# A change to a kernel

A Trainium2 kernel in raw Bass. Each change is traced through the code before it is run; then its result is given, and at the end why.

## The inputs

From the reference program:

~~~python
kernel_name = 'mk_decoder_postln_d1_seqx_r4_bd1d26'
~~~

The reference program's inputs, by name, type and shape:

~~~text
x: float32 [16, 256, 256]
ctx_1024: float32 [16, 256, 256]
L0_attn_wq: float32 [256, 256]
L0_attn_bq: float32 [256]
L0_attn_wk: float32 [256, 256]
L0_attn_bk: float32 [256]
L0_attn_wv: float32 [256, 256]
L0_attn_bv: float32 [256]
L0_attn_wo: float32 [256, 256]
L0_attn_bo: float32 [256]
L0_attn_w1: float32 [16, 256]
L0_attn_b1: float32 [256]
L0_attn_w2: float32 [256, 16]
L0_attn_b2: float32 [16]
L0_attn_hadamard: float32 [8, 8]
L0_attn_rot: float32 [16, 8, 3]
L0_xattn_wq1: float32 [16, 16, 16]
L0_xattn_wk1: float32 [16, 16, 16]
L0_xattn_wq2: float32 [16, 16, 16]
L0_xattn_wk2: float32 [16, 16, 16]
L0_xattn_wv: float32 [16, 16, 16]
L0_xattn_wo: float32 [256, 256]
L0_xattn_gain: float32 []
L0_ffn_router_w: float32 [256, 4]
L0_ffn_router_b: float32 [4]
L0_ffn_load_balancer: float32 [4]
L0_ffn_sw_w1: float32 [256, 1024]
L0_ffn_sw_w3: float32 [256, 1024]
L0_ffn_sw_w2: float32 [1024, 256]
L0_ffn_me_eq_w: float32 [256, 256]
L0_ffn_me_eq_b: float32 [256]
L0_ffn_me_wv: float32 [256, 256]
L0_ffn_me_bv: float32 [256]
L0_ffn_me_wo: float32 [256, 256]
L0_ffn_me_bo: float32 [256]
L0_ffn_me_c1w: float32 [256, 512]
L0_ffn_me_c1b: float32 [512]
L0_ffn_me_c2w: float32 [512, 256]
L0_ffn_me_c2b: float32 [256]
L0_ffn_ce_syn_w: float32 [256, 256]
L0_ffn_ce_syn_b: float32 [256]
L0_ffn_ce_wv: float32 [256, 256]
L0_ffn_ce_bv: float32 [256]
L0_ffn_ce_wo: float32 [256, 256]
L0_ffn_ce_bo: float32 [256]
L0_ffn_ce_n1g: float32 [256]
L0_ffn_ce_n1b: float32 [256]
L0_ffn_ce_f1w: float32 [256, 512]
L0_ffn_ce_f1b: float32 [512]
L0_ffn_ce_f2w: float32 [512, 256]
L0_ffn_ce_f2b: float32 [256]
L0_ffn_ce_n2g: float32 [256]
L0_ffn_ce_n2b: float32 [256]
L0_ffn_ce_gen_w: float32 [256, 256]
L0_ffn_ce_gen_b: float32 [256]
L0_ffn_ml_w1: float32 [256, 1024]
L0_ffn_ml_b1: float32 [1024]
L0_ffn_ml_w2: float32 [1024, 256]
L0_ffn_ml_b2: float32 [256]
~~~

## The kernel

This version passes the check below. Parts that the changes do not touch are left out, as marked.

~~~python
from contextlib import ExitStack
from concourse import mybir
F32 = mybir.dt.float32
F32R = mybir.dt.float32r
ALU = mybir.AluOpType
ACT = mybir.ActivationFunctionType
AX = mybir.AxisListType
NP = 8
TOK = 512
EPS = 1e-5
SPARE = 163840
TWO_PI = 6.283185307179586
CONST = {}
def const_columns():
    at = 0
# ... lines 16 to 24 left out
        self.at = {}
    def wait_ge(self, sem, count):
        if count > self.at.get(sem.name, 0):
            self.e.wait_ge(sem, count)
            self.at[sem.name] = count
# ... lines 30 to 50 left out
class Place:
    def __init__(self, M, at):
        self.M, self.at = M, at
    def __call__(self, name, shape, dt=F32):
        size = 4
        for n in shape[1:]:
            size *= n
        with ExitStack() as here:
            if self.at:
                self.M.sbt(here, f"below_{name}", [128, self.at // 4])
            t = self.M.sbt(here, name, shape, dt)
        self.at += (size + 31) // 32 * 32
        return t
def due(step, first, every, count):
    k, r = divmod(step - first, every)
    return k if r == 0 and 0 <= k < count else None
def f32(ap):
    return ap.bitcast(F32)
def mm(e, o, l, r, start, stop):
    return e.matmul(o, l, r, start=start, stop=stop, skip_group_check=True)
def mm3(e, o, lh, ll, rh, rl, first, last):
    mm(e, o, lh, rh, first, False)
    mm(e, o, lh, rl, False, False)
    return mm(e, o, ll, rh, False, last)
def dma(e, o, i, sem):
    e.dma_start(o, i).then_inc(sem, 16)
class Mem:
    def __init__(self, nc, ctx, a, out):
        self.nc, self.ctx, self.a, self.out = nc, ctx, a, out
        self.PP = [ctx.enter_context(nc.psum_tensor(f"ps{i}", [128, 2, 512], F32)) for i in range(4)]
        self.P = [self.PP[i // 2][:, i % 2, :] for i in range(8)]
# ... lines 82 to 86 left out
        self.cols = Place(self, 41472)("cols", [128, 20])
        self.BC = Place(self, 46272)("BC", [128, 3, 256])
        self.Wme = Place(self, 4096)("W_me", [128, 2, 2, 512], F32R)
        self.Wce = Place(self, SPARE)("W_ce", [128, 2, 2, 260], F32R)
# ... lines 91 to 102 left out
        at, n = CONST[name]
# ... lines 104 to 114 left out
def phase_a(M):
    nc, a, P, PP, X1, C, ident, nhalf = M.nc, M.a, M.P, M.PP, M.X1, M.C, M.ident, M.nhalf
    NIT = 2 * NP
    NJ = 4 * NIT
    put = Place(M, 0)
# ... lines 120 to 123 left out
    QS1 = Place(M, SPARE)("QS1", [128, 2, 3, TOK], F32R)
# ... lines 125 to 162 left out
    M.spare = SPARE
# ... lines 164 to 230 left out
    def sync(e, first, step):
# ... lines 232 to 236 left out
        def stack(n, c):
            i = n % 3
            w.wait_ge(dve_qs, 4 * n + 2 * c + 2)
            w.wait_ge(pe_w1, 16 * (n - 2))
            w.wait_ge(pool_hi, 2 * n + c + 1)
            for h in range(8):
                dma(e, f32(ST[i][64 * c:64 * c + 48, h, :]), f32(tile(n)[16 * h:16 * h + 16, c, :, :]), d_st[i][c])
# ... lines 244 to 264 left out
        for c in range(2):
            stack(1, c)
        for J in PERIODS:
# ... lines 268 to 289 left out
            if pr is not None:
                stack(*pr)
# ... lines 292 to 297 left out
    def tensor(e, first, step):
# ... lines 299 to 309 left out
        def means(m, free):
# ... lines 311 to 313 left out
            for c in range(2):
                for k in range(2):
                    t = mm(e, P[6][:, 4 * c:4 * c + 4], wvo[:, 0, k, 128 * c:128 * c + 128], XS[:, k, :], c == 0 and k == 0, k == 1)
            t.then_inc(pe_mv, 1)
            return dve_mm, 2 * m + 1
        def means2(m, free):
            w.wait_ge(dve_mm, 2 * m + 2)
            w.wait_ge(*free)
            for k in range(2):
                for b in range(4):
                    t = mm(e, P[6][32 * b:32 * b + 32, 0:256], MM[:, k, b, :], wvo[:, 1, k, :], k == 0, k == 1)
            t.then_inc(pe_mb, 1)
            return dve_mb, m + 1
        def w1(s):
# ... lines 328 to 336 left out
            for c in range(2):
                t = mm(e, P[2 * b + c][:, :], w1s[64 * c:64 * c + 48, 128 * half:128 * half + 128], ST[n % 3][64 * c:64 * c + 48, q, :], True, True)
            t.then_inc(pe_w1, 1)
        def w2(j, free):
# ... lines 341 to 343 left out
            for half in range(2):
                for k in range(4):
                    t = mm(e, P[6][32 * k:32 * k + 32, :], w2p[:, half, :], H1[(4 * j + 2 * half + k // 2) % 8][:, k % 2, :], half == 0, half == 1)
            t.then_inc(pe_w2, 1)
            return dve_ee, j + 1
        def combine_pairs(n, free):
# ... lines 350 to 355 left out
            for g in range(4):
                o = P[7][32 * g:32 * g + 32, :]
                if p < 4:
                    mm(e, o, cs[:, 0, 4 * g + p, :], EE[:, g, :], True, False)
                else:
                    t = mm(e, o, C[:, at:at + 32], EE[:, g, :], True, True)
            if p < 4:
                for half in range(2):
                    for g in range(4):
                        t = mm(e, P[7][32 * g:32 * g + 32, 256 * half:256 * half + 256], cs[:, 1, 4 * g + p, :],
# ... lines 366 to 368 left out
        def norms(n, free):
            w.wait_ge(act_sq, n + 1)
            w.wait_ge(*free)
            for b in range(2):
                t = mm(e, P[7][32 * b:32 * b + 16, 0:256], M.const("hones"), SQ[:, 256 * b:256 * b + 256], True, True)
            t.then_inc(pe_qq, 1)
            return (dve_sm, n // 2 + 1) if n % 2 else (dve_km, n // 2 + 1)
        def attend(p):
# ... lines 377 to 380 left out
            for v in range(2):
                for u in range(2):
                    r = 64 * (p % 2) + 32 * u
                    t = mm(e, P[6 + u][:, 256 * v:256 * v + 256], TA[r:r + 32, 128 * v:128 * v + 128], MB[r:r + 32, :], v == 0, True)
# ... lines 385 to 392 left out
        for h in range(2):
            mm(e, P[4][:, 32 * h:32 * h + 32], w2T[:, 0, 128 * h:128 * h + 128], hri[:, 0, 0:32], h == 0, False)
            mm(e, P[4][:, 32 * h:32 * h + 32], w2T[:, 1, 128 * h:128 * h + 128], hri[:, 1, 0:32], False, True)
        mm(e, P[5][:, 0:1], hri[:, 0, :], b2c[:, 0:1], True, False)
        mm(e, P[5][:, 0:1], hri[:, 1, :], b2c[:, 1:2], False, True).then_inc(pe_fold, 1)
# ... lines 398 to 469 left out
    def vector(e, first, step):
        w = Passed(e)
        seq = Chain(w, dve_seq)
        def split_x(p, k):
# ... lines 474 to 477 left out
            elif k == 1:
                w.wait_ge(dve_x, 2 * p + 1)
                e.tensor_tensor(XH[p % 2][:, :, 1, :], XT[:, :, :], f32(XH[p % 2][:, :, 0, :]), ALU.subtract).then_inc(dve_x, 1)
            else:
# ... lines 482 to 484 left out
                e.tensor_reduce(XS[:, :, q:q + 2], XT[:, :, :].rearrange("q c (b t) -> q c b t", b=2), AX.X, ALU.add).then_inc(dve_xs, 1)
        def attended(p):
            w.wait_ge(pe_att, p + 1)
            w.wait_ge(d_xm, 16 * (p + 1))
            for u in range(2):
                x1 = X1[:, 4 * p + 2 * u:4 * p + 2 * u + 2, :]
                e.tensor_tensor(x1, P[6 + u][:, :].rearrange("q (v n) -> q v n", v=2), XM[:, 2 * u:2 * u + 2, :], ALU.add).then_inc(dve_x1, 1)
        def project(n, c, b):
# ... lines 493 to 498 left out
            e.tensor_scalar(QS[:, c, 0, :], P[b][:, :], bias, None, ALU.add).then_inc(dve_qs, 1)
            w.wait_ge(dve_qs, 4 * n + 2 * c + 1)
            e.scalar_tensor_tensor(out=QS[:, c, 1, :], in0=P[b][:, :], scalar=bias, in1=f32(QS[:, c, 0, :]),
                                   op0=ALU.add, op1=ALU.subtract).then_inc(dve_qs, 1)
        def angles():
            w.wait_ge(d_rot, 16)
            e.tensor_scalar(ang[:, 0, :], rot[:, :], 0.5, TWO_PI / 4, ALU.mult, ALU.add)
# ... lines 506 to 513 left out
            seq.done(e.scalar_tensor_tensor(out=ang[:, :, :], in0=angf[:, :, :], scalar=-TWO_PI, in1=ang[:, :, :], op0=ALU.mult, op1=ALU.add))
            for sign, op in ((-1.0, ALU.is_gt), (1.0, ALU.is_lt)):
# ... lines 516 to 518 left out
                seq.done(e.tensor_tensor(ang[:, :, :], ang[:, :, :], neg[:, :, :], ALU.add))
# ... lines 520 to 538 left out
        e.scalar_tensor_tensor(out=w1s[:, :], in0=f32(w1h[:, :]), scalar=lom[:, 0:1], in1=w1r[:, :], op0=ALU.mult, op1=ALU.add).then_inc(dve_w1s, 1)
# ... lines 540 to 554 left out
        for J in PERIODS:
            for j in ((J - 2,) if J < NJ else (J - 2, J - 1) if J == NJ else ()):
# ... lines 557 to 560 left out
                e.tensor_scalar(EE[:, j % 4, :], P[6][:, :], b2p[:, 0:1], None, ALU.add).then_inc(dve_ee, 1)
# ... lines 562 to 565 left out
            if m is not None:
                w.wait_ge(pe_mv, m + 1)
                e.tensor_scalar(MV[:, 0, :], P[6][:, 0:4], 1.0 / 256, bqk[:, 2, 0:1], ALU.mult, ALU.add)
                e.tensor_scalar(MV[:, 1, :], P[6][:, 4:8], 1.0 / 256, bqk[:, 2, 1:2], ALU.mult, ALU.add).then_inc(dve_mm, 1)
# ... lines 570 to 589 left out
            if m is not None:
# ... lines 591 to 593 left out
                e.tensor_tensor(MB[:, :], P[6][:, 0:256], BO[:, :], ALU.add).then_inc(dve_mb, 1)
# ... lines 595 to 636 left out
    def gpsimd(e, first, step):
# ... lines 638 to 649 left out
        for J in PERIODS:
# ... lines 651 to 654 left out
            if p is not None:
# ... lines 656 to 658 left out
                one.done(e.tensor_scalar(RS[:, :], AG[:, :, 1], EPS, None, ALU.add), pool_seq)
# ... lines 660 to 665 left out
    ends = {"xs": (dve_xs, NP), "stack": [(d_st[0][c], 128 * 5) for c in range(2)], "nrm": dve_nrm, "w1": pe_w1, "w2": (pe_w2, NJ),
# ... lines 667 to 669 left out
NU = 4 * NP
NB = 2 * NP
NS = 8 * NU
LAST_STEP = NS + 51
def phase_b(M, a_end):
    nc, a, P, PP, X1, ident, nhalf = M.nc, M.a, M.P, M.PP, M.X1, M.ident, M.nhalf
    put = Place(M, 0)
# ... lines 677 to 690 left out
    PR = put("PR", [128, 2, 16, 16])
    OC = put("OC", [128, 2, 8, 16])
    OQ = put("OQ", [128, 16, 16])
    VT = [VT0, put("VT1", [128, 4, 16, 32])]
    ones = put("ones_b", [4, 2, TOK], F32R)
    NR0 = put("NR0", [32, 256], F32R)
    OH = put("OH", [128, 2, 2, 2, 2, 128], F32R)
    ON = Place(M, 156928)("ON", [128, 2, 128])
    put = Place(M, M.spare)
    CR = put("CR", [128, 2, TOK])
    put.at = M.spare + 4160
    bd = put("bd", [128, 5, 2, 128])
    wor = put("wor", [128, 2, 256])
    put.at = M.spare + 4160
    QT = [put("QT0", [128, 4, 2, 256], F32R), QT1]
    NM = [put(f"NM{i}", [128, 2, 2, 2, 4]) for i in range(2)]
    NS2 = [put(f"NS2_{i}", [128, 8, 2, 4], F32R) for i in range(2)]
    NR = [NR0, put("NR1", [32, 256], F32R)]
    ngain = put("ngain", [128, 1])
    gains = put("gains", [128, 1])
    kones = put("kones_b", [4, 2])
    ZR = put("ZR", [128, 2, 4, 2])
    VM = put("VM", [128, 16])
    VR = put("VR", [128, 16])
# ... lines 715 to 721 stand in the diff
    T = {}
    n = 0
    for name, wd in (("me_c1w", 512), ("me_woT", 256), ("ce_wvT", 256), ("ce_wo", 256), ("me_wvT", 256),
                     ("me_eqT", 256), ("ce_synT", 256), ("router_w", 4), ("ce_gen_w", 256), ("ce_f1w", 512)):
        T[name] = FB[:, n:n + 2 * wd].rearrange("p (k n) -> p k n", k=2)
        n += 2 * wd
    R1, R2 = [FB[:, n + 1024 * i:n + 1024 * i + 1024].rearrange("p (k n) -> p k n", k=2) for i in range(2)]
# ... lines 729 to 736 stand in the diff
    d_ones = M.sem("b_ones")
    d_cr = M.sem("b_cr")
    d_ld = [[M.sem(f"b_ld{i}_{h}") for h in range(4)] for i in range(2)]
    d_mr = [M.sem(f"b_mr{i}") for i in range(2)]
    d_T = M.sem("b_T")
    d_V = M.sem("b_V")
    pe_g = M.sem("b_pe_g")
    pe_k = M.sem("b_pe_k")
    pe_x = M.sem("b_pe_x")
    pe_v = M.sem("b_pe_v")
    pe_max = M.sem("b_pe_max")
    pe_rows = M.sem("b_pe_rows")
    pe_st = M.sem("b_pe_st")
    pe_pv = M.sem("b_pe_pv")
    pe_o = M.sem("b_pe_o")
    pe_n = M.sem("b_pe_n")
    pe_out = M.sem("b_pe_out")
    pe_fold = M.sem("b_pe_fold")
    act_g = M.sem("b_act_g")
    act_k = M.sem("b_act_k")
    act_x = M.sem("b_act_x")
    act_vt = M.sem("b_act_vt")
    act_nr = M.sem("b_act_nr")
    act_ex = M.sem("b_act_ex")
# ... lines 761 to 774 left out
    dve_fold = M.sem("b_dve_fold")
# ... lines 776 to 784 left out
    def after(w, *names):
        for name in names:
            if name == "stack":
                for end in a_end[name]:
                    w.wait_ge(*end)
            else:
                w.wait_ge(*a_end[name])
    def after_stack(w, n):
        w.wait_ge(a_end["w1"], 16 * (n + 1))
    def k_due(s):
        for m in range(2):
            B = due(s, 8 * m - 37, 16, NB)
            if B is not None:
                return B, m
        return None
    def x_due(s):
        return due(s, -41, 16, NB)
    def v_due(s):
        for i, at in enumerate((-17, -7, -3, -1)):
            p = due(s, at, 32, NP)
            if p is not None and (p > 1 or i):
                return p, i
        for p, at in enumerate((-11, 23)):
            if s == at:
                return p, 0
        return None
# ... lines 811 to 819 stand in the diff
            u = due(s, 5 + 4 * f, 8, NU)
            if u is not None:
                return u, f
        return None
    def values_due(s):
        return due(s, 2, 2, 4 * NU)
    def rows_due(s):
        return due(s, -5, 8, NU)
# ... lines 828 to 834 stand in the diff
            w.wait_ge(pool_c, 4 * p)
            dma(e, CR[:, :, :], ctxT[:, :, p * TOK:(p + 1) * TOK], d_cr)
        def ones_rows(i):
            w.wait_ge(dve_w, 5)
            if i:
                after(w, "w2")
            else:
                after_stack(w, 14)
            for g in range(2):
                dma(e, f32(KT[i][64 * g + 48:64 * g + 52, :, :, :]).rearrange("r i m t -> r i (m t)"),
                    f32(ones[:, :, :]).rearrange("r m t -> r (m t)").unsqueeze(1).to_broadcast([4, 4, 1024]), d_ones)
        def load(B, i):
            p, c = B // 2, B % 2
            if B == 0:
                after_stack(w, 14)
                w.wait_ge(dve_w, 4)
                w.wait_ge(pe_g, 1)
            if B == 1:
                after(w, "w2")
            w.wait_ge(pool_ks, 2 * B + 2)
            w.wait_ge(dve_ks, 2 * B + 2)
            w.wait_ge(pe_st, 16 * (B - 2) + 8 + 2 * i + 2)
            k, q = KT[B % 2], QT[B % 2]
            for g in range(2):
# ... lines 859 to 870 left out
        def load_fold():
# ... lines 872 to 875 left out
            for name in T:
                dma(e, T[name], a[name].rearrange("(c p) n -> p c n", c=2), d_T)
            w.wait_ge(d_ones, 80)
            for o, name in ((vb, "vb"), (vc, "vc"), (v2, "v2"), (br[:, :, :], "br"), (cols[:, :], "cols")):
                dma(e, o, a[name], d_V)
            dma(e, BC[:, 0, :], a["BC"][:, 0, :], d_V)
        def first(i):
            if i == 0:
                load_ctx(0)
            elif i == 1:
# ... lines 886 to 889 left out
        def step(s):
# ... lines 891 to 900 left out
            for i, at in enumerate((-16, -6)):
                if s == at:
                    ones_rows(i)
            if s == NS - 28:
                load_fold()
        return first, step
    def tensor(e):
# ... lines 908 to 935 left out
        def maxima(s):
            u, i, qc = s // 8, s % 8 // 2, s % 2
# ... lines 938 to 942 left out
            for g in range(2):
                t = mm(e, PP[qc][:, g, :].rearrange("p (m n) -> p m n", m=2), q[64 * g:64 * g + 48, i, b, 128 * qc:128 * qc + 128],
                       k[64 * g:64 * g + 48, i, :, 256 * b:256 * b + 256], True, True)
            t.then_inc(pe_max, 1)
        def rows(u):
            w.wait_ge(dve_ns, 2 * u + 2)
            w.wait_ge(*free[6])
            for qc in range(2):
                t = e.transpose(low[0:32, 128 * qc:128 * qc + 128], f32(NS2[u % 2][:, 4 * qc:4 * qc + 4, :, :]).rearrange("p g l n -> p (g l n)"), ident)
            t.then_inc(pe_rows, 1)
            free[6] = (act_nr, u + 1)
        def scores(s):
# ... lines 955 to 960 left out
            for kc in range(2):
                for g in range(2):
                    t = mm(e, P[4 + g][:, 256 * kc:256 * kc + 256], k[64 * g:64 * g + 52, i, m, 256 * b + 128 * kc:256 * b + 128 * kc + 128],
                           q[64 * g:64 * g + 52, i, b, :], kc == 0, True)
            t.then_inc(pe_st, 1)
        def values(v):
# ... lines 967 to 972 left out
            for kc in range(2):
                for g in range(2):
                    for m in range(2):
                        j = 2 * g + m
                        t = mm(e, P[6][32 * j:32 * j + 32, 0:256], VT[p % 2][:, 2 * b + kc, 8 * c + 2 * i + g, :],
                               PX[(2 * v + m) % 3][:, g, kc, :], kc == 0, kc == 1)
            t.then_inc(pe_pv, 1)
            free[6] = (act_ot, v + 1)
        def turn_o(u, f):
            w.wait_ge(act_ot, 4 * u + 2 * f + 2)
            w.wait_ge(*free[7])
            for qc in range(2):
                for i in range(2):
                    t = e.transpose(P[7][:, 256 * qc + 128 * i:256 * qc + 128 * i + 128], OT[f][:, i, 128 * qc:128 * qc + 128], ident)
            t.then_inc(pe_o, 1)
            free[7] = (dve_pr, 2 * u + f + 1)
        def turn_n(u):
            w.wait_ge(pool_on, u + 1)
            w.wait_ge(*free[7])
            for qc in range(2):
                t = e.transpose(P[7][:, 128 * qc:128 * qc + 128], ON[:, qc, :], ident)
            t.then_inc(pe_n, 1)
            free[7] = (dve_oh, u + 1)
        def output(p, b, qc):
            w.wait_ge(dve_oh, 4 * p + 3 + b)
            w.wait_ge(dve_w, 4)
            w.wait_ge(*free[6])
            for c in range(2):
                t = mm3(e, low, OH[:, b, c, 0, qc, :], OH[:, b, c, 1, qc, :], wo[:, c, 0, :], wo[:, c, 1, :], c == 0, c == 1)
# ... lines 1002 to 1009 stand in the diff
            w.wait_ge(dve_red, NS)
            w.wait_ge(dve_fold, f - 1)
            if f < 12 and PRODUCTS[f // 2]:
                dst, left, right, n, there = PRODUCTS[f // 2]
                c = f % 2
                w.wait_ge(dve_fold, there)
                for k in range(2):
                    t = mm(e, P[b][:, 0:n], left[:, k, 128 * c:128 * c + 128], right[:, k, :], k == 0, k == 1)
            elif f == 8:
                for v, m in ((0, RI), (1, T["ce_wo"])):
                    for k in range(2):
                        t = mm(e, P[b][:, 0:256], vc[:, v, k, :], m[:, k, :], v == 0 and k == 0, v == 1 and k == 1)
# ... lines 1022 to 1033 stand in the diff
            w.wait_ge(*free[6])
            for m in range(2):
                for c in range(2):
                    t = mm(e, P[6][:, 128 * (2 * m + c):128 * (2 * m + c) + 128], bd[:, 2 * m + 1, c, :], bd[:, 2 * m, c, :], m == 0 and c == 0, True)
            t.then_inc(pe_g, 1)
            free[6] = (dve_g, 1)
        def step(s):
            if 0 <= s + LEAD < NS:
                maxima(s + LEAD)
            if 0 <= s < NS:
                scores(s)
            v = values_due(s)
            if v is not None:
                values(v)
            u = rows_due(s)
            if u is not None:
                rows(u)
            o = turn_o_due(s)
            if o is not None:
                turn_o(*o)
            u = turn_n_due(s)
            if u is not None:
                turn_n(u)
            k = k_due(s)
# ... lines 1058 to 1072 left out
    def scalar(e):
# ... lines 1074 to 1076 left out
        def first():
            after(w, "xs", "stack")
# ... lines 1079 to 1090 left out
        def step(s):
# ... lines 1092 to 1137 left out
            if 0 <= s < NS:
# ... lines 1139 to 1143 left out
    def vector(e):
# ... lines 1145 to 1149 left out
        def first():
            after(w, "stack")
# ... lines 1152 to 1158 left out
            e.scalar_tensor_tensor(out=gains[:, :], in0=M.const("second"), scalar=ngain[:, 0:1], in1=M.const("others"),
                                   op0=ALU.mult, op1=ALU.add).then_inc(dve_gain, 1)
            w.wait_ge(d_w, 32)
            w4 = bd[:, 4, :, :].rearrange("p c (h e) -> p (c h) e", e=16)
            seq.done(e.tensor_reduce(VM[:, :], w4, AX.X, ALU.add))
# ... lines 1164 to 1171 left out
        def step(s):
            o = out_due(s - 1)
            if o is not None:
                p, b, qc = o
                tile = 4 * p + 2 * b + qc
                w.wait_ge(pe_out, tile + 1)
                e.tensor_tensor(X1[:, tile, :], X1[:, tile, :], low, ALU.add).then_inc(dve_x2, 1)
# ... lines 1179 to 1189 left out
            if 0 <= t < NS:
                u, i, qc = t // 8, t % 8 // 2, t % 2
                w.wait_ge(pe_max, t + 1)
                e.tensor_reduce(NM[u % 2][:, qc, :, :, i], PP[qc][:, :, :].rearrange("p g (m k) -> p g m k", m=2),
# ... lines 1194 to 1202 left out
            if u is not None:
                w.wait_ge(act_oq, u + 1)
                w.wait_ge(pool_on, u)
                e.tensor_reduce(VR[:, :], OQ[:, :, :], AX.X, ALU.add).then_inc(dve_vr, 1)
# ... lines 1207 to 1211 left out
            if s == -45:
                after_stack(w, 13)
                e.tensor_copy(wo[:, :, 0, :], wor[:, :, :]).then_inc(dve_w, 1)
                w.wait_ge(dve_w, 3)
                e.tensor_tensor(wo[:, :, 1, :], wor[:, :, :], f32(wo[:, :, 0, :]), ALU.subtract).then_inc(dve_w, 1)
            if s == -26:
                w.wait_ge(d_ones, 16)
                e.tensor_copy(ones[:, :, :], kones[:, :].unsqueeze(2).to_broadcast([4, 2, TOK])).then_inc(dve_w, 1)
            u = turn_n_due(s - 1)
            if u is not None:
                c, b = u // 2 % 2, u % 2
                w.wait_ge(act_oh, u + 1)
                e.tensor_tensor(OH[:, b, c, 1, :, :], low7.rearrange("p (q t) -> p q t", q=2), f32(OH[:, b, c, 0, :, :]), ALU.subtract).then_inc(dve_oh, 1)
            for v in range(4):
                p = due(s, 57 + 2 * v, 32, NP)
                if p is not None:
                    w.wait_ge(dve_x2, 4 * p + 4)
                    seq.done(e.bn_stats(BN[:, v, :], X1[:, 4 * p + v, :]))
            p = due(s, 65, 32, NP)
            if p is not None:
                seq.wait()
                w.wait_ge(pool_nrm, p)
                for v in range(4):
                    t = e.bn_aggr(AG[:, v, :], BN[:, v, :])
# ... lines 1236 to 1242 stand in the diff
                    router = T["router_w"][:, c, :]
                    w.wait_ge(pool_c, 4 * NP)
                    e.tensor_copy(Wce[:, 0, c, 256:260], router)
                    seq.done(e.tensor_copy(Wce[:, 0, c, 0:256], o[:, 0:256]))
                    seq.wait()
                    e.tensor_tensor(Wce[:, 1, c, 256:260], router, f32(Wce[:, 0, c, 256:260]), ALU.subtract)
                    t = e.tensor_tensor(Wce[:, 1, c, 0:256], o[:, 0:256], f32(Wce[:, 0, c, 0:256]), ALU.subtract)
                elif 10 <= f < 12:
                    c = f % 2
                    seq.done(e.tensor_copy(Wme[:, 0, c, :], o))
                    seq.wait()
                    t = e.tensor_tensor(Wme[:, 1, c, :], o, f32(Wme[:, 0, c, :]), ALU.subtract)
                elif f < 12 and PRODUCTS[f // 2]:
                    dst, left, right, n, there = PRODUCTS[f // 2]
                    c = f % 2
                    t = e.tensor_copy(dst[:, c, 0:n], o[:, 0:n])
                    if f < 2:
                        seq.done(t)
                        seq.wait()
                        t = e.tensor_tensor(RI[:, c, 128 * c:128 * c + 128], RI[:, c, 128 * c:128 * c + 128], ident, ALU.add)
                elif f == 8:
# ... lines 1264 to 1271 stand in the diff
        w = Passed(e)
        one = Serial(w)
        def split_ctx(p, k):
            c = k // 2
            hi = CH[p % 2][:, c, 0, :]
            one.wait()
            if k % 2 == 0:
                w.wait_ge(d_cr, 16 * (p + 1))
                w.wait_ge(pe_v, 4 * (p - 1))
                if p == 1:
                    after(w, "combine")
                one.done(e.tensor_copy(hi, CR[:, c, :]), pool_c)
            else:
                one.done(e.tensor_tensor(CH[p % 2][:, c, 1, :], CR[:, c, :], f32(hi), ALU.subtract), pool_c)
        def clear_vt(i):
            one.wait()
            one.done(e.memset(VT[i][:, :, :, :], 0.0), pool_vt)
            one.wait()
            one.done(e.memset(VT[i][:, :, :, 16:17], 1.0), pool_vt)
        def first():
            after(w, "xs", "stack")
            for k in range(4):
                split_ctx(0, k)
        def step(s):
# ... lines 1296 to 1325 left out
            if u is not None:
                w.wait_ge(dve_pr, 2 * u + 2)
                one.wait()
                one.done(e.tensor_tensor(OC[:, :, :, :].rearrange("p q h e -> p (q h) e"), PR[:, :, 0::2, :].rearrange("p q h e -> p (q h) e"),
                                         PR[:, :, 1::2, :].rearrange("p q h e -> p (q h) e"), ALU.add), pool_oc)
            u = due(s, 15, 8, NU)
            if u is not None:
                w.wait_ge(dve_vr, u + 1)
                one.wait()
                one.done(e.tensor_scalar(VR[:, :], VR[:, :], EPS, None, ALU.add), pool_seq)
# ... lines 1336 to 1342 left out
            if p is not None:
                w.wait_ge(dve_ag, p + 1)
                one.wait()
                one.done(e.tensor_scalar(RS[:, :], AG[:, :, 1], EPS, None, ALU.add), pool_seq)
# ... lines 1347 to 1355 left out
    M.br = br
    ends = {"gathered": [(d_ld[i % 2][i // 2], 64 * NP) for i in range(8)], "values": pe_pv, "scores": pe_st, "projected": (pe_v, 4 * NP),
            "turned": (pe_o, 2 * NU), "small": (d_V, 96), "folds": dve_fold, "normalised": pool_nrm, "output": (pe_out, 4 * NP)}
    return sync, tensor, scalar, vector, gpsimd, ends
TILES = (("ce_f1w", 0, 12288, 2, 512), ("ce_f2w", 0, 20480, 4, 256), ("me_c2w", 0, 28672, 4, 256), ("ce_gen_w", 0, 53248, 2, 256),
# ... lines 1361 to 1363 left out
LOADS = {238: (("sw_w1", 0), ("sw_w3", 0)), 243: (("sw_w2", 0), ("sw_w1", 1)), 258: (("sw_w3", 1), ("sw_w2", 1)),
         259: (("ce_f1w", 0), ("ce_f2w", 0), ("me_c2w", 0)), 278: (("ml_w1", 0), ("ce_gen_w", 0)), 279: (("ml_w1", 1), ("ml_w2", 0), ("ml_w2", 1))}
POOL_TAKES = {243: ("sw_w1", 0), 245: ("sw_w3", 0)}
DVE_TAKES = {250: ("sw_w2", 0), 255: ("sw_w1", 1)}
CHUNK_TAKES = {1: ("sw_w3", 1), 3: ("sw_w2", 1), 5: ("ce_f1w", 0), 6: ("ce_f2w", 0), 8: ("me_c2w", 0), 9: ("ml_w1", 0), 11: ("ml_w1", 1),
# ... lines 1369 to 1386 left out
def phase_c(M, b_end):
    nc, a, P, X1, ident, nhalf = M.nc, M.a, M.P, M.X1, M.ident, M.nhalf
    W = {}
    RAW = {}
    for name, q, at, k, n in TILES:
        W[name, q] = Place(M, at)(f"W_{name}{q}", [128, 2, k, n], F32R)
        RAW[name, q] = Place(M, at + 4 * k * n)(f"R_{name}{q}", [128, k, n])
    W["ce", 0] = M.Wce
    W["me", 0] = M.Wme
    cols, BC, br = M.cols, M.BC, M.br
    NTh = Place(M, 0)("NTh", [128, 2, TOK], F32R)
    put = Place(M, 36864)
    NTl = put("NTl", [128, 2, TOK], F32R)
    put = Place(M, 41568)
# ... lines 1401 to 1404 left out
    put = Place(M, 42176)
    GF = [put(f"GF{i}", [128, TOK]) for i in range(2)]
    put = Place(M, 49344)
# ... lines 1408 to 1416 left out
    XH = Place(M, 65536)("XC", [128, 2, 2, TOK], F32R)
    NN = Place(M, 81920)("NN", [128, 4, 256])
    RR = Place(M, 86016)("RR", [128, 4, 256])
    put = Place(M, 90112)
    GH = [put(f"GH{i}", [128, 2, TOK], F32R) for i in range(4)]
    bf = GF[0][:, 0:256]
    gathered = b_end["gathered"]
# ... lines 1424 to 1466 left out
    def split(w, name, q):
        if (name, q) in ORDER:
            w.wait_ge(dve_w, ORDER.index((name, q)) + 1)
        elif name in ("ce", "me"):
            w.wait_ge(b_end["folds"], 12)
# ... lines 1472 to 1476 left out
        return 3 * j + 1
    def out_stats(j):
        return 3 * j + 3
    def sync(e):
        w = Passed(e)
        def ask(name, q, sem):
            if name in ("sw_w1", "sw_w3", "ml_w1"):
                i = a[name].rearrange("(k p) n -> p k n", k=2)[:, :, 512 * q:512 * q + 512]
            elif name in ("ce_f1w", "ce_gen_w"):
                i = a[name].rearrange("(k p) n -> p k n", k=2)
            else:
                i = a[name].rearrange("(k p) n -> p k n", p=128)[:, 4 * q:4 * q + 4, :]
            dma(e, RAW[name, q][:, :, :], i, sem)
        def early(s):
            if s == 238:
                for end in gathered:
                    w.wait_ge(*end)
                for o, i in ((BC[:, 1:3, :], a["BC"][:, 1:3, :]), (bf, a["BC"][:, 3, :]), (RB[:, :, :], a["RB"]), (gc[:, :, :], a["gc"])):
                    dma(e, o, i, d_tc)
                w.wait_ge(b_end["values"], 112)
                w.wait_ge(*b_end["projected"])
            if s == 243:
                w.wait_ge(b_end["scores"], 240)
            if s == 258:
# ... lines 1501 to 1507 stand in the diff
            for way in LOADS.get(s, ()):
                ask(*way, d_g[s])
        def rest():
            for j in range(NP - 1):
                w.wait_ge(dve_ctr, out_stats(j) + 1)
                dma(e, out_tm[:, 4 * j:4 * j + 4, :], X1[:, 4 * j:4 * j + 4, :], d_out)
            for u in range(2):
                t = 4 * NP - 4 + 2 * u
                w.wait_ge(dve_ctr, 3 * NP + u)
                dma(e, out_tm[:, t:t + 2, :], X1[:, t:t + 2, :], d_out)
            w.wait_ge(d_out, 16 * (NP + 1))
        return early, rest
    def tensor(e):
        w = Passed(e)
        free = M.free
        free[0] = free[1] = (b_end["folds"], 12)
        def load_x(j):
            w.wait_ge(b_end["normalised"], j + 1)
            for c, b in enumerate(in_bank(j)):
                if j:
                    w.wait_ge(*free[b])
                for i in range(4):
                    t = e.transpose(P[b][:, 128 * i:128 * i + 128], X1[:, 4 * j + i, 128 * c:128 * c + 128], ident)
                t.then_inc(pe_x, 1)
                free[b] = (dve_x, 2 * j + c + 1)
        def synergy(j):
# ... lines 1534 to 1536 left out
            for i, b in enumerate(SYN_BANKS):
# ... lines 1538 to 1562 left out
        def generate(j):
# ... lines 1564 to 1566 left out
            for i, b in enumerate(GEN_BANKS):
# ... lines 1568 to 1577 left out
        def layer(name, hc, hi, lo, b):
            q = 0 if name in ("ce_f1w", "me") else hc // 4
# ... lines 1580 to 1584 left out
        def first(j, i):
# ... lines 1586 to 1594 left out
                if hc > 1:
                    w.wait_ge(dve_b, 8 * j + hc - 1)
                else:
                    w.wait_ge(*free[b + 1])
                layer("sw_w3", hc, hi, lo, b + 1).then_inc(pe_b, 1)
                return
            if x == "ce":
                w.wait_ge(dve_nt, 2 * j + 2)
                if hc % 2:
                    w.wait_ge(dve_b, 8 * j + 7 + hc // 2)
                else:
                    w.wait_ge(act_g, 24 * j + 7 + hc // 2)
            else:
                w.wait_ge(act_g, 24 * j + i - 3)
            if x == "ce":
                t = layer("ce_f1w", hc, NTh, NTl, b)
            else:
                t = layer("me" if x == "me" else "ml_w1", hc, hi, lo, b)
            t.then_inc(pe_a, 1)
        def second(n, tiles=range(4), done=pe_second):
            j, i = n // 24, n % 24
            x, hc = chunk(i)
            name, last = {"sw": ("sw_w2", 7), "ce": ("ce_f2w", 3), "me": ("me_c2w", 3), "ml": ("ml_w2", 7)}[x]
            g = GH[n % 4]
# ... lines 1619 to 1625 stand in the diff
                if hc == 0 and v % 2 == 0:
                    if x == "me":
                        w.wait_ge(dve_ff, 2 * j + u + 1)
                    else:
                        w.wait_ge(dve_add, ADDS * j + 2 * u + {"sw": -2, "ce": 2, "ml": second_added(j) + 2}[x])
                t = mm3(e, o, g[:, 0, 128 * v:128 * v + 128], g[:, 1, 128 * v:128 * v + 128], wt[:, 0, hc % 4, :], wt[:, 1, hc % 4, :],
                        hc == 0 and v % 2 == 0, hc == last)
            if done is pe_second or hc == last:
                t.then_inc(done, 1)
        def work(j, i):
            first(j, i)
            if i == 5:
                turn_n(j)
            if i == 20:
                gen_turn(j)
            if i == 22:
                generate(j)
            if i >= LAG:
                if i < 23 or j + 1 < NP:
                    second(24 * j + i - LAG)
            elif i and j:
                second(24 * j + i - LAG)
            if i == 23 and j + 1 < NP:
                load_x(j + 1)
# ... lines 1650 to 1667 left out
    def scalar(e):
        w = Passed(e)
        def load_x(j):
            w.wait_ge(b_end["scores"], 240)
            w.wait_ge(pe_a, 24 * j)
            for c, b in enumerate(in_bank(j)):
                w.wait_ge(pe_x, 2 * j + c + 1)
                e.activation(XH[:, c, 0, :], P[b], ACT.Copy).then_inc(act_x, 1)
        def take(name, q):
            hi, raw = W[name, q][:, 0, :, :], RAW[name, q][:, :, :]
            landed(w, name, q)
            if name in ("ce_f1w", "ce_gen_w"):
                w.wait_ge(d_tc, 64)
                v = 0 if name == "ce_f1w" else 1
                for k in range(2):
                    t = e.activation(hi[:, k, :], raw[:, k, :], ACT.Copy, bias=0.0, scale=gc[:, v, k:k + 1])
            else:
                t = e.activation(hi, raw, ACT.Copy)
            t.then_inc(act_w, 1)
        def work(j, i):
            n = 24 * j + i
            x, hc = chunk(i)
            g, o = GF[n % 2], P[first_bank(i)]
            w.wait_ge(pe_a, n + 1)
            w.wait_ge(dve_h, 2 * n - 2)
            w.wait_ge(dve_rb, 1)
# ... lines 1694 to 1700 stand in the diff
            if i == 3:
# ... lines 1702 to 1708 stand in the diff
                    e.activation(NTh[:, c, :], P[7 - c], ACT.Copy).then_inc(act_nt, 1)
            if i == 20:
                w.wait_ge(pe_a, 24 * j + 12)
                for c in range(2):
                    w.wait_ge(pe_gt, 2 * j + c + 1)
                    e.activation(NTh[:, c, :], P[7 - c], ACT.Copy).then_inc(act_gt, 1)
            if i == 23 and j + 1 < NP:
                load_x(j + 1)
            if j == 0 and i in CHUNK_TAKES:
                take(*CHUNK_TAKES[i])
        def early(s):
            if s == INPUT + 1:
                load_x(0)
            if s in EARLY:
                work(0, EARLY[s])
        def rest():
            for j in range(NP):
                for i in range(0 if j else len(EARLY), 24):
                    work(j, i)
        return early, rest
    def vector(e):
        w = Passed(e)
        seq = Chain(w, dve_seq)
        def load_x(j):
            for c, b in enumerate(in_bank(j)):
                w.wait_ge(act_x, 2 * j + c + 1)
                e.tensor_tensor(XH[:, c, 1, :], P[b], f32(XH[:, c, 0, :]), ALU.subtract).then_inc(dve_x, 1)
        def take(name, q):
# ... lines 1737 to 1743 left out
            if name in ("ce_f1w", "ce_gen_w"):
                v = 0 if name == "ce_f1w" else 1
# ... lines 1746 to 1751 left out
        def rows():
            w.wait_ge(d_tc, 64)
            e.tensor_tensor(RB[:, 0, :], RB[:, 0, :], RB[:, 1, :], ALU.add)
            e.tensor_tensor(BC[:, 2, :], BC[:, 2, :], bf, ALU.add).then_inc(dve_rb, 1)
            w.wait_ge(b_end["folds"], 10)
# ... lines 1757 to 1759 left out
        def synergy(j):
            w.wait_ge(dve_rb, 1)
            w.wait_ge(b_end["folds"], 9)
            w.wait_ge(b_end["values"], 128)
            w.wait_ge(pe_nt, 2 * j)
            for i, b in enumerate(SYN_BANKS):
                w.wait_ge(pe_syn, 4 * j + i + 1)
                e.tensor_tensor(NN[:, i, :], P[b][:, 0:256], BC[:, 0, :], ALU.add)
                e.tensor_tensor(LG[:, i, :], P[b][:, 256:260], RB[:, 0, :], ALU.add).then_inc(dve_syn, 1)
# ... lines 1769 to 1783 left out
        def route(j):
# ... lines 1785 to 1798 left out
            seq.done(e.tensor_tensor(ge, ge, gt, ALU.add))
            seq.wait()
            seq.done(e.tensor_reduce(SL[:, :, :].rearrange("p t i -> p (t i)"), GE[:, :, :, :].rearrange("p t i j -> p (t i) j"), AX.X, ALU.add))
            seq.wait()
            seq.done(e.tensor_scalar(SL[:, :, :], SL[:, :, :], 1.5, None, ALU.is_ge))
        def route2(j):
# ... lines 1805 to 1807 left out
            seq.done(e.tensor_reduce(SS[:, :], LS[:, :, :], AX.X, ALU.add))
# ... lines 1809 to 1812 left out
        def route3(j):
            w.wait_ge(act_ls, j + 1)
            seq.done(e.tensor_scalar(LS[:, :, :], LS[:, :, :], 0.5, 0.5, ALU.mult, ALU.add))
# ... lines 1816 to 1822 left out
        def add_expert(j, k, n, count):
# ... lines 1824 to 1826 left out
            for v in range(4):
                o = P[4 + v // 2][:, 256 * (v % 2):256 * (v % 2) + 256]
                e.scalar_tensor_tensor(out=X1[:, 4 * j + v, :], in0=o, scalar=PB[:, v, k:k + 1], in1=X1[:, 4 * j + v, :],
                                       op0=ALU.mult, op1=ALU.add).then_inc(dve_add, 1)
        def add_bias(j, k):
            w.wait_ge(dve_br, 1)
            w.wait_ge(dve_add, ADDS * j + 4 * k + (0 if j else 4))
            for v in range(4):
                e.scalar_tensor_tensor(out=X1[:, 4 * j + v, :], in0=BR[:, k - 1, :], scalar=PB[:, v, k:k + 1], in1=X1[:, 4 * j + v, :],
                                       op0=ALU.mult, op1=ALU.add).then_inc(dve_add, 1)
        def generate(j):
            w.wait_ge(dve_add, ADDS * j + 20)
            for v, b in enumerate(GEN_BANKS):
                w.wait_ge(pe_gen, 4 * j + v + 1)
                e.scalar_tensor_tensor(out=X1[:, 4 * j + v, :], in0=P[b][:, 0:256], scalar=PB[:, v, 2:3], in1=X1[:, 4 * j + v, :],
                                       op0=ALU.mult, op1=ALU.add).then_inc(dve_add, 1)
        def scaled(j):
            w.wait_ge(dve_ctr, syn_stats(j) + 1)
            w.wait_ge(pe_gt, 2 * j)
            w.wait_ge(*b_end["turned"])
            seq.done(e.tensor_tensor(RR[:, :, :], NN[:, :, :], BC[:, 1, :].unsqueeze(1).to_broadcast([128, 4, 256]), ALU.mult))
        def shifted(j):
            seq.wait()
            e.tensor_tensor(RR[:, :, :], RR[:, :, :], BC[:, 2, :].unsqueeze(1).to_broadcast([128, 4, 256]), ALU.add).then_inc(dve_rr, 1)
        def ff_add(j):
            w.wait_ge(pe_second, 24 * j + 12)
            w.wait_ge(dve_rr, j + 1)
            for u in range(2):
                e.tensor_tensor(RR[:, 2 * u:2 * u + 2, :], P[4 + u].rearrange("p (v n) -> p v n", v=2), RR[:, 2 * u:2 * u + 2, :],
                                ALU.add).then_inc(dve_ff, 1)
        def work(j, i):
# ... lines 1858 to 1865 left out
            w.wait_ge(b_end["scores"], 256)
# ... lines 1867 to 1926 left out
        def rest():
# ... lines 1928 to 1933 left out
            for u in range(2):
                w.wait_ge(pe_last, u + 1)
                w.wait_ge(dve_add, ADDS * NP - 4)
                for v in (2 * u, 2 * u + 1):
                    o = P[4 + u][:, 256 * (v % 2):256 * (v % 2) + 256]
                    e.scalar_tensor_tensor(out=x1[:, v, :], in0=o, scalar=PB[:, v, 3:4], in1=x1[:, v, :],
                                           op0=ALU.mult, op1=ALU.add).then_inc(dve_add, 1)
# ... lines 1941 to 1955 left out
    def gpsimd(e):
# ... lines 1957 to 1965 left out
        def root(q):
# ... lines 1967 to 1969 left out
            one.done(e.tensor_scalar(RS[:, :], AG[:, :, 1], EPS, None, ALU.add), pool_seq)
# ... lines 1971 to 1984 left out
        def rest():
# ... lines 1986 to 1988 left out
            for u in range(2):
# ... lines 1990 to 1993 left out
                one.done(e.tensor_scalar(rs, ag, EPS, None, ALU.add), pool_seq)
# ... lines 1995 to 2000 left out
        M = Mem(nc, ctx, a, out)
# ... lines 2002 to 2051 left out
def layout(inputs):
    import numpy as np
    g = {k: np.asarray(v) for k, v in inputs.items()}
# ... lines 2055 to 2057 left out
    f = np.float32
    x = g["x"].reshape(4096, 256)
    ctxv = g["ctx_1024"].reshape(4096, 256)
    c = np.zeros((128, NCONST), f)
    def put(name, v):
        at, n = CONST[name]
        c[:, at:at + n] = v
    p = np.arange(128)
    put("ident", np.eye(128, dtype=f))
    k32 = np.arange(32)
    put("sre", ((p[:, None] // 32 == k32[None] // 8) & (p[:, None] % 32 == k32[None] % 8)).astype(f))
    put("sim", ((p[:, None] // 32 == k32[None] // 8) & (p[:, None] % 32 == 8 + k32[None] % 8)).astype(f))
    put("hones", (p[:, None] // 8 == np.arange(16)[None]).astype(f))
    hm = np.zeros((128, 2, 16), f)
    slot = np.arange(16)
# ... lines 2073 to 2075 left out
    i4 = np.arange(4)
    put("upper", (i4[:, None] < i4[None]).astype(f).reshape(1, 16))
    put("lower", (i4[:, None] > i4[None]).astype(f).reshape(1, 16))
    put("hmask", hm.reshape(128, 32))
    lo = np.zeros((128, 1), f)
# ... lines 2081 to 2084 left out
    put("second", second.astype(f))
    put("others", (~second).astype(f))
    r = {"consts": c, "x": x, "xT": x.T, "gain": np.broadcast_to(X["gain"].reshape(1, 1), (128, 1))}
    for k in ("wq", "wk", "wv", "wo"):
        r[k] = A[k]
    w1 = np.zeros((128, 256), f)
    for k in range(2):
        w1[64 * k:64 * k + 48] = np.repeat(A["w1"], 3, 0)
    r["w1s"] = w1
    ones = np.zeros((4, 2), f)
# ... lines 2095 to 2097 left out
    r["b1c"] = A["b1"].reshape(2, 128).T
    r["bqkv"] = np.stack([A[k].reshape(2, 128).T for k in ("bq", "bk", "bv")], 1)
    r["w2T"] = A["w2"].T.reshape(2, 8, 256).transpose(1, 0, 2)
    hri = np.zeros((8, 2, 128), f)
    for j in range(4):
        for k in range(2):
            hri[:, k, 32 * j + 8 * k:32 * j + 8 * k + 8] = A["hadamard"]
    r["hri"] = hri
    r["b2c"] = A["b2"].reshape(2, 8).T
    rot = np.zeros((128, 4, 4), f)
    for k in range(4):
        rot[:, k, :] = A["rot"][head[4 * k + p // 32], 0:4, 0]
    r["rotP"] = rot.reshape(128, 16)
    r["bo"] = A["bo"].reshape(1, 256)
    bd = np.zeros((128, 5, 2, 128), f)
    for k, name in enumerate(("wq1", "wk1", "wq2", "wk2", "wv")):
        for c in range(2):
            for h in range(8):
                w = X[name][8 * c + h]
                bd[16 * h:16 * h + 16, k, c, 16 * h:16 * h + 16] = w.T if name == "wv" else w
    r["bdw"] = bd
    r["xwoT"] = X["wo"].T
    r["ctxT"] = ctxv.T
    for k in ("sw_w1", "sw_w3", "sw_w2", "ml_w1", "ml_w2", "me_c1w", "me_c2w", "ce_wo", "router_w", "ce_gen_w", "ce_f1w", "ce_f2w"):
        r[k] = Fn[k]
    for k, w in (("me_eqT", "me_eq_w"), ("me_wvT", "me_wv"), ("me_woT", "me_wo"), ("ce_synT", "ce_syn_w"), ("ce_wvT", "ce_wv")):
# ... lines 2124 to 2130 stand in the diff
    r["br"] = np.repeat(np.stack([Fn[k] for k in ("me_c2b", "ce_gen_b", "ml_b2")])[None], 128, 0)
    r["cols"] = np.concatenate([col("me_c1b"), col("ce_f1b"), col("ml_b1"), np.zeros((128, 4), f)], 1)
    r["BC"] = np.repeat(np.stack([Fn[k] for k in ("ce_bo", "ce_n1g", "ce_n1b", "ce_f2b")])[None], 128, 0)
    r["RB"] = np.repeat(np.stack([Fn["router_b"], Fn["load_balancer"]])[None], 128, 0)
    return {k: np.ascontiguousarray(v) for k, v in r.items()}
_OUT = "out_0_dram"
def kernel(**inputs):
    import numpy as np
    import concourse.bacc as bacc
    from concourse.bass_utils import run_bass_kernel_spmd
    nc = bacc.Bacc("TRN2", target_bir_lowering=False, num_devices=1)
    laid = layout(inputs)
    aps = {k: nc.dram_tensor(f"in_{k}_dram", v.shape, mybir.dt.from_np(v.dtype), kind="ExternalInput").ap()
           for k, v in laid.items()}
    out = nc.dram_tensor(_OUT, (4096, 256), F32, kind="ExternalOutput").ap()
    build_program(nc, aps, out)
    r = run_bass_kernel_spmd(nc, [{f"in_{k}_dram": v for k, v in laid.items()}], core_ids=[0])
    return r.results[0][_OUT].reshape(16, 256, 256)
~~~

## The check

Each version is built for the chip and then run in the instruction-level simulator with its race detector on. The run must end, and the outputs must be finite and agree with the reference within bounds. A version can fail by a data race, a semaphore race, a deadlock, NaN or inf, wrong values, a read of memory that it has not written, or a refusal by the build. The simulator fills memory that was never written with NaN and refuses most reads of bytes that still belong to an earlier tile. The race detector takes semaphore waits and drains, with what follows from them, as order. Queue order serves between TensorE's matmuls and transposes, except in the row-tile case below; on another engine it does not order a compute instruction's write after an earlier compute instruction's read, whatever the distance. It also counts as data races, when nothing orders them, two engines on one PSUM bank and 32-partition quadrant, reads included; two matmuls from different row tiles of one tiling mode into one bank and quadrant; and two Pool instructions in which different Q7 cores both read or both write the same 16 partitions, the cores being counted from each operand's start partition. A wait on an engine's compute instruction covers its earlier compute instructions. Most reads of SBUF or PSUM bytes last written under another tensor's name are refused, padding included.

## Change 1, to the kernel above

~~~diff
--- before.py
+++ after.py
@@ -715,7 +715,7 @@
     BN = put("BNb", [128, 4, 6])
     AG = put("AGb", [128, 4, 2])
     RS = put("RSb", [128, 4])
-    FB = Place(M, 0)("FB", [128, 8976])
+    FB = Place(M, 0)("FB", [128, 9228])
     br = Place(M, 143360)("br", [128, 3, 256])
     cols, BC, Wce, Wme = M.cols, M.BC, M.Wce, M.Wme
     ctxT = a["ctxT"].rearrange("(c p) t -> p c t", c=2)
@@ -729,8 +729,10 @@
     n += 2048
     RI = FB[:, n:n + 512].rearrange("p (k n) -> p k n", k=2)
     vc = FB[:, n + 512:n + 1024].rearrange("p (v k n) -> p v k n", v=2, k=2)
-    vb = FB[:, n + 1024:n + 1032].rearrange("p (v k) -> p v k", v=4)
-    v2 = FB[:, n + 1032:n + 1288].rearrange("p (k n) -> p k n", k=2)
+    v2 = FB[:, n + 1024:n + 1280].rearrange("p (k n) -> p k n", k=2)
+    vb = FB[:, n + 1280:n + 1538]
+    rows4 = vb[:, 0:256].rearrange("p (v k m) -> p v k m", v=4, k=2)
+    sums, BS = vb[:, 256:258], T["me_eqT"].rearrange("p k n -> p (k n)")
     PRODUCTS = ((RI, T["ce_wvT"], T["ce_wo"], 256, 0), (R1, T["me_woT"], T["me_c1w"], 512, 0), (Wce, T["ce_synT"], RI, 256, 2),
                 (R2, T["me_wvT"], R1, 512, 4), None, (Wme, T["me_eqT"], R2, 512, 8))
     d_w = M.sem("b_w")
@@ -811,9 +813,11 @@
     def out_due(s):
         for b in range(2):
             for qc in range(2):
-                p = due(s, 41 + 8 * b + 4 * qc, 32, NP)
+                p = due(s, 41 + 8 * b + 4 * qc, 32, NP - 1)
                 if p is not None:
                     return p, b, qc
+                if s == (NS + 11, NS + 13, NS + 19, NS + 21)[2 * b + qc]:
+                    return NP - 1, b, qc
         return None
     def turn_o_due(s):
         for f in range(2):
@@ -828,7 +832,7 @@
     def turn_n_due(s):
         return due(s, 23, 8, NU)
     def fold_due(s):
-        return due(s, NS - 12, 1, 13)
+        return 13 if s == NS + 2 else due(s, NS - 12, 1, 13)
     def sync(e):
         w = Passed(e)
         def load_ctx(p):
@@ -1002,8 +1006,8 @@
             t.then_inc(pe_out, 1)
             free[6] = (dve_x2, 4 * p + 2 * b + qc + 1)
         def fold(f):
-            b = f % 2 if f < 12 else 4
-            if f == 12:
+            b = f % 2 if f < 12 else f - 8
+            if f >= 12:
                 w.wait_ge(act_ex, NS)
             w.wait_ge(d_T, 160)
             w.wait_ge(d_V, 96)
@@ -1022,12 +1026,14 @@
             elif f == 9:
                 for k in range(2):
                     t = mm(e, P[b][:, 0:256], v2[:, k, :], T["ce_gen_w"][:, k, :], k == 0, k == 1)
+            elif f == 12:
+                for k in range(2):
+                    for v, m in enumerate((R2, R1, T["me_c1w"], T["ce_f1w"])):
+                        t = mm(e, P[b][32 * v:32 * v + 32, :], rows4[:, v, k, :], m[:, k, :], k == 0, k == 1)
             else:
-                for col in range(8):
-                    at = 128 * (col % 4)
-                    for v, m in ((0, R2), (1, R1), (2, T["me_c1w"])) if col < 4 else ((3, T["ce_f1w"]),):
-                        for k in range(2):
-                            t = mm(e, P[b][:, col:col + 1], m[:, k, at:at + 128], vb[:, v, k:k + 1], col == 0 and v == 0 and k == 0, True)
+                w.wait_ge(dve_fold, 13)
+                for c in range(4):
+                    t = mm(e, P[b][:, 2 * c:2 * c + 2], BS[:, 128 * c:128 * c + 128], sums, c == 0, True)
             t.then_inc(pe_fold, 1)
         def first():
             w.wait_ge(d_w, 32)
@@ -1236,7 +1242,7 @@
                 t.then_inc(dve_ag, 1)
             f = fold_due(s - 1)
             if f is not None:
-                o = P[f % 2 if f < 12 else 4]
+                o = P[f % 2 if f < 12 else f - 8]
                 w.wait_ge(pe_fold, f + 1)
                 if 4 <= f < 6:
                     c = f % 2
@@ -1264,8 +1270,11 @@
                     t = e.tensor_tensor(BC[:, 0, :], BC[:, 0, :], o[:, 0:256], ALU.add)
                 elif f == 9:
                     t = e.tensor_tensor(br[:, 1, :], br[:, 1, :], o[:, 0:256], ALU.add)
+                elif f == 12:
+                    t = e.tensor_copy(BS, o)
                 else:
-                    t = e.tensor_tensor(cols[:, 0:8], cols[:, 0:8], o[:, 0:8], ALU.add)
+                    c8 = cols[:, 0:8].rearrange("p (x c) -> p c x", x=2)
+                    t = e.tensor_tensor(c8, c8, o[:, 0:8].rearrange("p (c x) -> p c x", x=2), ALU.add)
                 t.then_inc(dve_fold, 1)
         return first, step
     def gpsimd(e):
@@ -1501,7 +1510,7 @@
                 w.wait_ge(b_end["scores"], 256)
                 w.wait_ge(b_end["values"], 128)
             if s == 259:
-                w.wait_ge(b_end["folds"], 13)
+                w.wait_ge(b_end["folds"], 14)
             if s == 278:
                 w.wait_ge(*b_end["output"])
                 w.wait_ge(dve_br, 1)
@@ -1619,7 +1628,7 @@
             w.wait_ge(dve_h, 2 * n + 2)
             split(w, name, hc // 4)
             wt = W[name, hc // 4]
-            w.wait_ge(b_end["folds"], 13)
+            w.wait_ge(b_end["folds"], 14)
             for v in tiles:
                 u = v // 2
                 o = P[4 + u][:, 256 * (v % 2):256 * (v % 2) + 256]
@@ -1694,7 +1703,7 @@
             if x == "sw":
                 e.activation(g[:, :], o, ACT.Silu, bias=0.0, scale=1.0).then_inc(act_g, 1)
             else:
-                w.wait_ge(b_end["folds"], 13)
+                w.wait_ge(b_end["folds"], 14)
                 col = {"ce": 4, "me": 0, "ml": 8}[x] + hc
                 f = ACT.Relu if x == "ce" else ACT.Gelu
                 e.activation(g[:, :], o, f, bias=cols[:, col:col + 1], scale=1.0).then_inc(act_g, 1)
@@ -1702,7 +1711,7 @@
                 w.wait_ge(dve_ls, j + 1)
                 e.activation(LS[:, :, :], LS[:, :, :], ACT.Tanh, bias=0.0, scale=0.5).then_inc(act_ls, 1)
             if i == 5:
-                w.wait_ge(b_end["folds"], 13)
+                w.wait_ge(b_end["folds"], 14)
                 w.wait_ge(pe_gen, 4 * j)
                 for c in range(2):
                     w.wait_ge(pe_nt, 2 * j + c + 1)
@@ -2124,7 +2133,9 @@
         r[k] = Fn[w].T
     def col(name):
         return Fn[name].reshape(-1, 128).T
-    r["vb"] = np.stack([col(k) for k in ("me_eq_b", "me_bv", "me_bo", "ce_n1b")], 1)
+    vb = np.stack([col(k) for k in ("me_eq_b", "me_bv", "me_bo", "ce_n1b")], 1)
+    sums = np.stack([(p % 32 == 0) & (p < 96), p == 96], 1).astype(f)
+    r["vb"] = np.concatenate([np.repeat(vb.reshape(128, 8), 32, 1), sums], 1)
     r["vc"] = np.stack([np.repeat(col(k)[:, :, None], 128, 2) for k in ("ce_syn_b", "ce_bv")], 1)
     r["v2"] = np.repeat(col("ce_n2b")[:, :, None], 128, 2)
     r["gc"] = np.stack([col("ce_n1g"), col("ce_n2g")], 1)
~~~

### Trace

1. The hunks, in order.
 - `FB` grows from 8976 to 9228 floats.
 - `v2` moves to offset n+1024. `vb` becomes 258 floats, with views `rows4` and `sums`. `BS` names `T["me_eqT"]` flat.
 - `out_due` gives the last `p` steps NS+11, +13, +19, +21 (before: +9, +13, +17, +21).
 - `fold_due` gains fold 13 at NS+2.
 - Tensor `fold`: banks 4 and 5 for folds 12 and 13; fold 12 makes bias rows, fold 13 turns them into columns.
 - Vector: fold 12 copies P[4] to `BS`; fold 13 adds P[5] to `cols`.
 - Waits on `folds` 13 become 14 at four places (sync 259, `second`, scalar `work`, scalar i == 5).
 - `layout` builds the wider `vb`.

2. Size of `FB`. The widths of `T` sum to 512+6·256+4+256+512 = 2820, doubled 5640. R1 and R2 add 2048, so n = 7688. RI takes 7688–8200, vc 8200–8712, v2 8712–8968, vb 8968–9226, inside 9228. In bytes FB now ends at 36912 rather than 35904.

3. Who else has bytes 35904–36912? `cols` starts at 41472, and me_c2w at 28672 takes 2·4·256·4 = 8192 bytes and ends at 36864. `NTl` starts at 36864 and shares 48 bytes with the tail of vb. Could NTl be written before fold 13 has read `sums`? NTl is the low half that goes with NTh, and scalar writes NTh at i == 5 only after `w.wait_ge(b_end["folds"], 14)`. The vector's own NTl lines are left out, but the residual needs NTh. The phase B tenants of that strip (lines 677 to 690) and the first waits of `load_fold` are left out. The same load also fills `cols` at 41472 and BC at 46272, both above the strip, with no printed wait other than `d_ones`. Nothing printed puts a live tensor there.

4. Who writes `rows4` and `sums`? `dma(e, o, a[name], d_V)` fills vb with [128, 258] from `r["vb"]`: `vb.reshape(128, 8)` repeated 32 times gives 256 columns in order v, k, m, and `sums` adds 2. The count of small loads stays vb, vc, v2, br, cols, BC, six, so `d_V` 96 still holds. Fold waits for `d_V` 96 and `d_T` 160 before any of these reads. `p` is the arange(128) that other lines of `layout` also use; no printed line rebinds it.

5. Fold 12 arithmetic. For k = 0 all four v write P[4][32v:32v+32, 0:512] with start; for k = 1 they add with stop. By the Trainium skill's PSUM page, start clears bits over one bank and the quadrants written, so each quadrant's start touches only its own group even though the four groups are open together. Stationary is [128, 32], moving [128, 512], 512 fp32 in one bank. These are column tiles with full contraction, not different row tiles. R2, R1, me_c1w and ce_f1w are all [128, 2, 512]. After it, row 32v+m holds bias v times matrix v, for every m; all 128 partitions are written.

6. Fold 13 arithmetic. P[5][:, 2c:2c+2] = BS[:, 128c:128c+128].T @ sums. Column 0 of `sums` picks partitions 0, 32, 64, the three me terms; column 1 picks 96, the ce term. Start only at c = 0 clears the whole bank, then c = 1, 2, 3 find clear bits and overwrite. `c8` reorders cols 0–7 from (x c) to (c x); the PSUM view is (c x). So cols 0–3 get me chunk c and cols 4–7 get ce chunk c, as the old loop did with `col % 4`.

7. Is `BS` still wanted when the vector overwrites it? me_eqT is floats 3072–3584, bytes 12288–14336. Its last reader is fold 11, and the vector waits `pe_fold` 13, which covers earlier matmuls. `Wme` at 4096–12288 stops exactly at BS, so folds 10 and 11 do not touch it. Wme does overwrite me_woT to me_wvT, but fold 12 reads me_c1w at 0–4096, ce_f1w, R1 and R2, all outside. Fold 13 waits `dve_fold` 13 before reading BS. The ce_f1w load at 12288 comes at 259 after folds 14, and the vector's fourteenth increment follows `pe_fold` 14.

8. Bank order. P[4] and P[5] held scores; both folds wait `act_ex` NS. The exp lines are left out, but scores increments `pe_st` once for both g and PX holds both g, so one step covers both banks. The vector's copy reads P[4] while tensor writes P[5], a different bank. `second` writes P[4+u] only after folds 14. SYN_BANKS and GEN_BANKS are left out.

9. Branches. f = 13 fails `f < 12 and ...` in both engines, passes 8, 9 and 12, and lands in the else. `o = P[f - 8]` gives banks 4 and 5 on both sides. The vector reads at `fold_due(s - 1)`: fold 12 at NS+1, fold 13 at NS+3, well before LAST_STEP.

10. Could waiting for 14 hang? Tensor reaches fold 13 at step 258 and needs the vector's step 257. A `second` issued by tensor before step 258 would wait for ever. Second chunks come LAG chunks after the first, and phase C's vector work itself waits `scores` 256, met only after step 255. EARLY is left out, so the first `second` cannot be dated exactly. The sync wait at 259 is met by vector step 259, and nothing printed in that step waits on that load.

11. `out_due`. The last four outputs keep their order: 267, 269, 275, 277. `turn_n` for u = 30 is at 263 and u = 31 at 271, with the vector one step later, so `dve_oh` 31 and 32 come before the outputs. The vector reads at 268, 270, 276, 278. The sync load at 278 waits `pe_out` 32, whose last output stays at 277. bn_stats from 281 still follows. `free[6]` is set in issue order, so interleaving with phase C's P[6] stays guarded by waits. For p < 7 the steps are unchanged, and no new step meets one of those: p = 6 ends at 245.

12. Operand legality: VectorE writes SBUF fp32 from one PSUM input in both new lines, and matmul operands are fp32 views of FB in SBUF. The in-place add on `c8` uses one access pattern for input and output.

13. The riskiest new accesses are the write of BS over me_eqT, closed by the `pe_fold` wait, and vb's 48 bytes under NTl, closed by folds 14. The remaining doubt is in the unseen EARLY schedule and phase B tenants. A pass is forecast.

Verdict before the run: it passes the check (chance of passing: 77 in 100).

### Result

The version passed the check. It also gave the right result on a Trainium2 chip.

## Why change 1 passed

A near version read memory that it had not written, or went out of bounds:

~~~text
RuntimeError: Attempt to read data for sbuf tensor W_me (id: 15) accessed memory that's potentially conflicting with
  - FB (line 101, 
~~~

From that version to this one:

~~~diff
--- before.py
+++ after.py
@@ -733,5 +733,5 @@
     vb = FB[:, n + 1280:n + 1538]
     rows4 = vb[:, 0:256].rearrange("p (v k m) -> p v k m", v=4, k=2)
-    sums, BS = vb[:, 256:258], T["me_woT"].rearrange("p k n -> p (k n)")
+    sums, BS = vb[:, 256:258], T["me_eqT"].rearrange("p k n -> p (k n)")
     PRODUCTS = ((RI, T["ce_wvT"], T["ce_wo"], 256, 0), (R1, T["me_woT"], T["me_c1w"], 512, 0), (Wce, T["ce_synT"], RI, 256, 2),
                 (R2, T["me_wvT"], R1, 512, 4), None, (Wme, T["me_eqT"], R2, 512, 8))
~~~

The place that could most easily have broken is the scratch `BS`. Fold 12's `e.tensor_copy(BS, o)` overwrites 2048 bytes of `FB` after the folded weights are finished. The choice `BS = T["me_eqT"]` keeps it right.

In `FB`, me_woT holds bytes 4096–6144 and me_eqT 12288–14336. `Place(self, 4096)("W_me", [128, 2, 2, 512], F32R)` covers 4096–12288, so `BS` begins exactly where `W_me` ends. The last reader of me_eqT is fold 11, and the vector waits for `pe_fold` 13 before it copies.

The near version differs only in taking `T["me_woT"]`. Its `BS` is then `Wme[:, 0, 0, :]`, which fold 10 has already filled with a folded weight. Fold 12 writes bias rows over it under the name `FB`, and a later read through `W_me` meets them. The message names exactly these two tensors; the reading matmul is likely the `me` call of `layer`.

The deciding rule is the check's refusal of bytes last written under another tensor's name, which the message shows. On a chip the same overwrite would replace weights with bias rows (not run).

The trace in hindsight. The forecast was right. Step 7 decided it: it places me_eqT at 12288–14336, ends `Wme` at 12288 and names fold 11 as the last reader, which is the near version's fault in reverse.

Step 3 is false in "shares 48 bytes with the tail of vb", and step 13 repeats "vb's 48 bytes". vb ends at float 9226, byte 36904, so 40 of its bytes lie past 36864; 48 is the share of the whole of `FB`, padding included.

Step 8 is false where it says that the vector's copy reads P[4] "while tensor writes P[5]": fold 13 waits for `dve_fold` 13, which that copy raises, so the two follow one another. Step 7's "ce_f1w load at 12288" gives the start of the tile: `ask` fills `RAW`, which lies at 16384–20480, past `BS`. Neither slip touches the verdict.

Steps 3, 8 and 10 rested partly on left-out lines: the phase B tenants and the residual's write, the exp waits, and `EARLY`. The pass settles these for the simulator's run: no refused read in the strip, no bank race, no hang on `folds` 14.

To carry over. When a change reuses a finished operand's bytes as scratch, compute its byte range and check both that its last reader is waited for and that no tensor placed over that range has already been filled for later use.
